# A change to a kernel

A Trainium2 kernel in Tile. Each change is traced through the code before it is run; then its result is given, and at the end why.

## The kernel

This version passes the check below. Lines that stand in the diff are not repeated here, as marked.

~~~python
from contextlib import ExitStack
import concourse.bass as bass
import concourse.tile as tile
from concourse import mybir
from concourse._compat import with_exitstack
F32 = mybir.dt.float32
AF = mybir.ActivationFunctionType
ALU = mybir.AluOpType
PSUM = bass.MemoryType.PSUM
NL = 4
C = 64
K = 3
EPS = 1e-8
SCALE = 1.0 / float((C * K**2) ** 0.5)
BLUR2 = [x / 32.0 for x in (1.0, 6.0, 15.0, 20.0, 15.0, 6.0, 1.0)]
@with_exitstack
def kernel_body(
    ctx: ExitStack,
# ... lines 19 to 37 stand in the diff
    H = L // 2
    HB = B // 2
# ... lines 40 to 192 stand in the diff
                    src = wd[c if r == 0 else 1 - c]
                    nc.tensor.matmul(
                        ps[cols, r, k * C : (k + K) * C],
                        woi[rows, 2, k, :],
                        src[rows, :],
                        start=(k == 0),
                        stop=(k == K - 1),
                        skip_group_check=True,
                    )
        st = []
        for r in range(2):
            t = s_pool.tile([P, 5, C], F32, tag="S", name=f"S{q}_{r}")
            nc.scalar.activation(
                t.rearrange("c a o -> c (a o)"),
                ps[:, r, : 5 * C],
                AF.Copy,
                scale=tB[:, q, r : r + 1],
# ... lines 210 to 218 stand in the diff
            else:
                a, lo, m = slice(1, 4, 2), (e + 3) // 2, 2
            for r, rows in enumerate(HALF):
                for c, cols in enumerate(HALF):
                    src = st[c if r == 0 else 1 - c]
                    nc.tensor.matmul(
                        ps[cols, r, lo * C : (lo + m) * C],
                        E[rows, e + 2, :],
                        src[rows, a, :],
                        start=(n == 0),
                        stop=(n == 8),
                        skip_group_check=True,
                    )
        rt = []
        for r in range(2):
            t = r_pool.tile([P, 7, C], F32, tag="R", name=f"R{q}_{r}")
            nc.scalar.activation(
                t.rearrange("c t o -> c (t o)"), ps[:, r, : 7 * C], AF.Copy, scale=tC[:, q, r : r + 1]
# ... lines 237 to 245 stand in the diff
                wf_pool.tile([P, 3, 2, K * C], F32, tag="H", name=f"H{q}"),
            )
        W, H_ = Wq[q]
        for i, cl in enumerate(classes):
            for k in range(K):
                gs = [g for g in range(K) if 0 <= 3 * g + cl - k <= 6]
                lo, hi = 3 * gs[0] + cl - k, 3 * gs[-1] + cl - k + 1
                for r, rows in enumerate(HALF):
                    for c, cols in enumerate(HALF):
                        nc.tensor.matmul(
                            ps[cols, r, (K * i + gs[0]) * C : (K * i + gs[-1] + 1) * C],
                            woi[rows, 0, k, :],
                            rt[c][rows, lo:hi:3, :],
                            start=(k == 0),
                            stop=(k == K - 1),
                            skip_group_check=True,
                        )
        for i, cl in enumerate(classes):
            for r in range(2):
                nc.scalar.activation(
                    W[:, r, cl].rearrange("c g o -> c (g o)"),
                    ps[:, r, K * i * C : K * (i + 1) * C],
# ... lines 268 to 337 stand in the diff
                for c, cols in enumerate(HALF):
                    nc.tensor.matmul(
                        ps[r][cols, : HB * n].rearrange("c (b j) -> c b j", j=n),
                        wio[rows, 0, k, :],
                        Xs0[c][rows, :, k : k + n],
                        start=(k == 0),
                        stop=(k == K - 1),
                    )
# ... lines 346 to 357 stand in the diff
                    odd = part if c == 0 else 1 - part
                    tap = 2 * i + odd
                    col = 2 - i + (c + part if c else 0)
                    nc.tensor.matmul(
                        ps[r][cols, : HB * n].rearrange("c (b j) -> c b j", j=n),
                        g1[rows, tap, :],
                        Ye[c][rows, :, col : col + n],
                        start=(i == 0),
                        stop=(i == K - 1),
                    )
        for h in range(2):
            bs = slice(h * HB, (h + 1) * HB)
            v = ps[h][:, : HB * n].rearrange("c (b j) -> c b j", j=n)
            dst = Ue[h][:, :, 1 + part : 10 : 2]
            nc.vector.tensor_tensor(dst, v, spread(a1[:, bs], n), op=ALU.mult)
    def ends1_bias():
        for h in range(2):
            bs = slice(h * HB, (h + 1) * HB)
            dst = Ue[h][:, :, 1:10]
            nc.vector.scalar_tensor_tensor(
                dst, spread(b1s[:, bs], 9), 2.0, dst, op0=ALU.mult, op1=ALU.add
            )
            for rows, col in ((T, 1), (Bo, 9)):
                dst = Ue[h][rows, :, col]
                nc.vector.scalar_tensor_tensor(
                    dst, b1s[rows, bs], -0.25, dst, op0=ALU.mult, op1=ALU.add
# ... lines 384 to 390 stand in the diff
                    nc.tensor.matmul(
                        ps[r][cols, : HB * n].rearrange("c (b j) -> c b j", j=n),
                        wio[rows, 2, k, :],
                        Ue[c][rows, :, k + r : k + r + n],
                        start=(k == 0),
                        stop=(k == K - 1),
                    )
        for s in range(2):
            v = ps[s][:, : HB * n].rearrange("c (b j) -> c b j", j=n)
# ... lines 400 to 406 stand in the diff
                    lo = i + 2 * c
                    nc.tensor.matmul(
                        ps[r][cols, : HB * n].rearrange("c (b j) -> c b j", j=n),
                        g3[rows, i, :],
                        Ve[c][rows, :, lo : lo + 2 * n - 1 : 2],
                        start=(i == 0),
                        stop=(i == 5),
                    )
        for h in range(2):
            bs = slice(h * HB, (h + 1) * HB)
            v = ps[h][:, : HB * n].rearrange("c (b j) -> c b j", j=n)
            nc.vector.tensor_tensor(Oe[:, bs], v, spread(dm[:, 3, bs], n), op=ALU.mult)
        nc.vector.scalar_tensor_tensor(
            Oe[T], Oe[T], bb[T, 3:4], Xe[T, :, 1:4], op0=ALU.add, op1=ALU.add
        )
# ... lines 422 to 588 stand in the diff
    from concourse.bass_utils import run_bass_kernel_spmd
    x, cond, wts, bs, mw, mb = (
        np.asarray(a)
# ... lines 592 to 608 stand in the diff
    for name, a in ins.items():
        a = np.ascontiguousarray(a)
        arrays[f"in_{name}"] = a
        args.append(
            nc.dram_tensor(f"in_{name}", a.shape, mybir.dt.from_np(a.dtype), kind="ExternalInput").ap()
        )
    args.append(nc.dram_tensor("out_0", x.shape, F32, kind="ExternalOutput").ap())
    with tile.TileContext(nc) as tc:
        kernel_body(tc, *args)
    r = run_bass_kernel_spmd(nc, [arrays], core_ids=[0])
    return r.results[0]["out_0"]
~~~

## The check

Each version is built for the chip and then run in the instruction-level simulator with its race detector on. The run must end, and the outputs must be finite and agree with the reference within bounds. A version can fail by a data race, a semaphore race, a deadlock, NaN or inf, wrong values, a read of memory that it has not written, or a refusal by the build. The simulator fills memory that was never written with NaN and refuses most reads of bytes that still belong to an earlier tile. Tile gives a tile its slot at its first write; tiles of one tag take their slots in the order in which the code first writes them, while other ready work may be reordered; a deadlock over slots is found when the kernel is built.

## Change 1, to the kernel above

~~~diff
--- before.py
+++ after.py
@@ -19,19 +19,13 @@
     tc: tile.TileContext,
     x: bass.AP,
     x_ends: bass.AP,
-    style_t: bass.AP,
-    w_io: bass.AP,
-    w_oi: bass.AP,
-    w1_rev: bass.AP,
-    bias_t: bass.AP,
-    mw_t: bass.AP,
-    mb_t: bass.AP,
-    ident: bass.AP,
+    params_s: bass.AP,
+    params_io: bass.AP,
+    params_oi: bass.AP,
     out: bass.AP,
 ):
     nc = tc.nc
     B, _, L = x.shape
-    S = style_t.shape[0]
     P = 128
     NP = B // 2
     NQ = B // 4
@@ -40,153 +34,132 @@
     NT = 9
     T, Bo = slice(0, C), slice(C, P)
     HALF = (T, Bo)
+    nc_v, nc_a, nc_g = nc.vector, nc.scalar, nc.gpsimd
+    ctx.enter_context(tc.manual_schedule())
     const = ctx.enter_context(tc.tile_pool(name="const", bufs=1))
     setup = ctx.enter_context(tc.tile_pool(name="setup", bufs=2))
     wd_pool = ctx.enter_context(tc.tile_pool(name="wd_pool", bufs=4))
     s_pool = ctx.enter_context(tc.tile_pool(name="s_pool", bufs=4))
     r_pool = ctx.enter_context(tc.tile_pool(name="r_pool", bufs=4))
     wf_pool = ctx.enter_context(tc.tile_pool(name="wf_pool", bufs=3))
-    tpool = ctx.enter_context(tc.tile_pool(name="tpool", bufs=3))
+    tpool = ctx.enter_context(tc.tile_pool(name="tpool", bufs=4))
     mpool = ctx.enter_context(tc.tile_pool(name="mpool", bufs=2))
     gpool = ctx.enter_context(tc.tile_pool(name="gpool", bufs=2))
     opool = ctx.enter_context(tc.tile_pool(name="opool", bufs=4))
     ps_conv = ctx.enter_context(tc.tile_pool(name="ps_conv", bufs=2, space=PSUM))
     ps_w = ctx.enter_context(tc.tile_pool(name="ps_w", bufs=1, space=PSUM))
     ps_y = ctx.enter_context(tc.tile_pool(name="ps_y", bufs=1, space=PSUM))
-    styT = const.tile([S, B], F32, name="styT")
-    nc.sync.dma_start(styT, style_t)
-    mwT = const.tile([S, NL, 2, C], F32, name="mwT")
-    mb = const.tile([P, NL], F32, name="mb")
-    bb = const.tile([P, NL], F32, name="bb")
-    wio = const.tile([P, NL, K, C], F32, name="wio")
-    woi = const.tile([P, NL, K, C], F32, name="woi")
-    w1r = const.tile([P, K, C], F32, name="w1r")
-    idn = const.tile([P, C], F32, name="idn")
-    for h, rows in enumerate(HALF):
-        nc.scalar.dma_start(mwT[:, :, h, :], mw_t)
-        nc.scalar.dma_start(wio[rows], w_io)
-        nc.sync.dma_start(mb[rows], mb_t)
-        nc.sync.dma_start(bb[rows], bias_t)
-    for h, rows in enumerate(HALF):
-        nc.scalar.dma_start(woi[rows], w_oi)
-        nc.scalar.dma_start(w1r[rows], w1_rev)
-        nc.scalar.dma_start(idn[rows], ident)
+    NM = NL * 2 * C
+    par_s = const.tile([P, NM + B + 2 * NL], F32, name="par_s")
+    par_io = const.tile([P, (NL + 1) * K * C], F32, name="par_io")
+    par_oi = const.tile([P, NL * K * C + C], F32, name="par_oi")
+    nc.sync.dma_start(par_s, params_s)
+    nc.scalar.dma_start(par_io, params_io)
+    nc.sync.dma_start(par_oi, params_oi)
+    mwT = par_s[:, :NM].rearrange("s (l c) -> s l c", l=NL)
+    styT = par_s[:, NM : NM + B]
+    mb = par_s[:, NM + B : NM + B + NL]
+    bb = par_s[:, NM + B + NL :]
+    wio = par_io[:, : NL * K * C].rearrange("i (l k o) -> i l k o", l=NL, k=K)
+    w1r = par_io[:, NL * K * C :].rearrange("i (k o) -> i k o", k=K)
+    woi = par_oi[:, : NL * K * C].rearrange("o (l k i) -> o l k i", l=NL, k=K)
+    idn = par_oi[:, NL * K * C :]
     NX = 6
     Xs = [const.tile([P, L + 4], F32, name=f"X{i}") for i in range(NX)]
     def load(p):
-        src = x[2 * p : 2 * p + 2].rearrange("s c l -> (s c) l")
-        nc.sync.dma_start(Xs[p % NX][:, 1 : L + 1], src)
+        if p < NP:
+            src = x[2 * p : 2 * p + 2].rearrange("s c l -> (s c) l")
+            nc.sync.dma_start(Xs[p % NX][:, 1 : L + 1], src)
+    one = const.tile([P, 1], F32, name="one")
+    E = const.tile([P, NT, C], F32, name="E")
+    nc_v.memset(one, 1.0)
+    nc_v.memset(E, 0.0)
+    nc_a.activation(one, one, AF.Sqrt)
+    for X in Xs:
+        nc_g.memset(X[:, 0:1], 0.0)
+        nc_g.memset(X[:, L + 1 : L + 4], 0.0)
+    for p in range(3):
+        load(p)
     Xe = const.tile([P, B, 8], F32, name="Xe")
-    nc.gpsimd.memset(Xe[T, :, 0:1], 0.0)
-    nc.gpsimd.memset(Xe[Bo, :, 7:8], 0.0)
-    nc.sync.dma_start(Xe[T, :, 1:8], x_ends[0])
-    nc.sync.dma_start(Xe[Bo, :, 0:7], x_ends[1])
-    for X in Xs:
-        nc.gpsimd.memset(X[:, 0:1], 0.0)
-        nc.gpsimd.memset(X[:, L + 1 : L + 4], 0.0)
-    for p in range(4):
-        load(p)
     def unit(pool, name):
         return pool.tile([P, 2, 512], F32, tag="u", name=name)
-    def wps(name):
-        return unit(ps_conv, name)[:, 0, :]
-    def two(name):
-        u = unit(ps_conv, name)
-        return [u[:, 0, :], u[:, 1, :]]
+    ORDER = (2, 3, 1, 0)
     sc = const.tile([P, NL, B], F32, name="sc")
+    ssq = const.tile([P, NL, B], F32, name="ssq")
+    var = const.tile([P, NL, B], F32, name="var")
     dm = const.tile([P, NL, B], F32, name="dm")
-    for l in range(NL):
-        pt = wps(f"ps_s{l}")
-        nc.tensor.matmul(
-            pt[:, :B], mwT[:, l].rearrange("s h c -> s (h c)"), styT, start=True, stop=True
-        )
-        nc.vector.tensor_scalar(
-            sc[:, l, :], pt[:, :B], mb[:, l : l + 1], SCALE, op0=ALU.add, op1=ALU.mult
-        )
     wsq = const.tile([P, NL, K, C], F32, name="wsq")
-    nc.vector.tensor_mul(wsq, wio, wio)
-    q2 = const.tile([P, NL, 2, C], F32, name="q2")
-    nc.vector.tensor_add(q2[:, :, 0, :], wsq[:, :, 0, :], wsq[:, :, 1, :])
-    nc.vector.tensor_add(q2[:, :, 0, :], q2[:, :, 0, :], wsq[:, :, 2, :])
-    nc.vector.tensor_copy(q2[:, :, 1, :], q2[:, :, 0, :])
-    ssq = const.tile([P, NL, B], F32, name="ssq")
-    nc.vector.tensor_mul(ssq, sc, sc)
-    var = const.tile([P, NL, B], F32, name="var")
-    for l in range(NL):
-        pt = wps(f"ps_d{l}")
-        nc.tensor.matmul(
-            pt[:, :B],
-            q2[:, l].rearrange("i h o -> i (h o)"),
-            ssq[:, l, :],
-            start=True,
-            stop=True,
-        )
-        nc.vector.tensor_scalar(var[:, l, :], pt[:, :B], 0.5, EPS, op0=ALU.mult, op1=ALU.add)
-    nc.scalar.activation(dm, var, AF.Sqrt)
-    nc.vector.reciprocal(dm, dm)
+    mbs = const.tile([P, NL], F32, name="mbs")
+    nc_v.tensor_scalar_mul(mbs, mb, SCALE)
+    ps = unit(ps_conv, "psM")
+    for l in ORDER:
+        nc.tensor.matmul(ps[:, 0, l * B : (l + 1) * B], mwT[:, l], styT, start=True, stop=True)
+    for l in ORDER:
+        v = ps[:, 0, l * B : (l + 1) * B]
+        nc_a.activation(ssq[:, l, :], v, AF.Square, bias=mbs[:, l : l + 1], scale=SCALE)
+        nc_v.tensor_scalar(sc[:, l, :], v, mb[:, l : l + 1], SCALE, op0=ALU.add, op1=ALU.mult)
+    psV = unit(ps_conv, "psV")
+    for l in ORDER:
+        nc_a.activation(wsq[:, l], wio[:, l], AF.Square)
+        for k in range(K):
+            for cols in HALF:
+                nc.tensor.matmul(
+                    psV[cols, 0, l * B : (l + 1) * B],
+                    wsq[T, l, k, :],
+                    ssq[T, l, :],
+                    start=(k == 0),
+                    stop=(k == K - 1),
+                )
+    def table(name, src, two, mul=None, scale=None):
+        t = const.tile([P, NQ, 2], F32, name=name)
+        for rows, sel in zip(HALF, two):
+            sel = sel if isinstance(sel, tuple) else (sel,)
+            n = 2 // len(sel)
+            for i, s in enumerate(sel):
+                v, m = (
+                    z if z is None else z.rearrange("c (q s) -> c q s", s=4)[rows, :, s]
+                    for z in (src, mul)
+                )
+                dst = t[rows, :, n * i : n * (i + 1)]
+                if mul is None:
+                    nc_v.tensor_scalar(dst, v, 1.0 if scale is None else scale, None, op0=ALU.mult)
+                else:
+                    nc_v.tensor_mul(dst, v, m)
+        return t
+    def blur(i, j):
+        for b in range(i, j):
+            dst = E[:, b : b + K, :]
+            nc_v.scalar_tensor_tensor(dst, w1r, BLUR2[b], dst, op0=ALU.mult, op1=ALU.add)
     nw = const.tile([P, NL, B], F32, name="nw")
-    nc.vector.tensor_mul(nw, dm, dm)
-    nc.vector.tensor_mul(nw, nw, var)
-    nc.vector.tensor_scalar(nw, nw, -0.5, 1.5, op0=ALU.mult, op1=ALU.add)
-    nc.vector.tensor_mul(dm, dm, nw)
-    Da = const.tile([P, B], F32, name="Da")
-    Db = const.tile([P, B], F32, name="Db")
-    Dc = const.tile([P, B], F32, name="Dc")
-    nc.vector.tensor_mul(Da, sc[:, 3, :], dm[:, 2, :])
-    nc.vector.tensor_mul(Db, sc[:, 2, :], sc[:, 1, :])
-    nc.vector.tensor_mul(Dc, dm[:, 1, :], dm[:, 0, :])
-    def table(name, src, pairs):
-        t = const.tile([P, NQ, 2], F32, name=name)
-        v = src.rearrange("c (q s) -> c q s", s=4)
-        for j, two in enumerate(pairs):
-            for rows, s in zip(HALF, two):
-                nc.gpsimd.tensor_copy(t[rows, :, j], v[rows, :, s])
-        return t
-    tA = table("tA", Da, ((0, 1), (3, 2)))
-    tD = table("tD", dm[:, 3, :], ((0, 1), (3, 2)))
-    tB = table("tB", Db, ((0, 3), (2, 1)))
-    tC = table("tC", Dc, ((0, 2), (1, 3)))
-    t0 = table("t0", sc[:, 0, :], ((0, 1), (2, 3)))
-    t0h = const.tile([P, NQ, 2], F32, name="t0h")
-    nc.gpsimd.tensor_scalar_mul(t0h, t0, 0.5)
-    ones = const.tile([P, P], F32, name="ones")
-    nc.gpsimd.memset(ones, 0.0)
-    nc.gpsimd.memset(ones[T, :C], 1.0)
-    nc.gpsimd.memset(ones[Bo, C:], 1.0)
-    D3 = {}
-    def spread_d3(i):
-        n = 8
-        dg = setup.tile([P, n, C], F32, tag="dg", name=f"dg{i}")
-        d = tD.rearrange("c q j -> c (q j)")[:, n * i : n * (i + 1)]
-        nc.vector.tensor_tensor(
-            dg,
-            idn[:, None, :].to_broadcast([P, n, C]),
-            d[:, :, None].to_broadcast([P, n, C]),
-            op=ALU.mult,
-        )
-        ps = unit(ps_w, f"psD{i}")[:, 0, :]
-        nc.tensor.matmul(ps, ones, dg.rearrange("c n o -> c (n o)"), start=True, stop=True)
-        D3[i] = setup.tile([P, n, C], F32, tag="D3", name=f"D3_{i}")
-        nc.scalar.copy(D3[i].rearrange("c n o -> c (n o)"), ps)
-    E = const.tile([P, NT, C], F32, name="E")
-    nc.vector.memset(E, 0.0)
-    for b, f in enumerate(BLUR2):
-        dst = E[:, b : b + K, :]
-        nc.vector.scalar_tensor_tensor(dst, w1r, f, dst, op0=ALU.mult, op1=ALU.add)
+    def demod(ls):
+        v, y, n = var[:, ls], dm[:, ls], nw[:, ls]
+        src = psV[:, 0, :].rearrange("c (l b) -> c l b", l=NL)[:, ls]
+        nc_v.tensor_scalar(v, src, EPS, None, op0=ALU.add)
+        nc_a.activation(n, v, AF.Sqrt)
+        nc_v.reciprocal(y, n)
+        nc_v.tensor_mul(n, y, v)
+        nc_v.scalar_tensor_tensor(n, n, -0.5, y, op0=ALU.mult, op1=ALU.mult)
+        nc_v.scalar_tensor_tensor(y, n, 1.5, y, op0=ALU.add, op1=ALU.mult)
+    blur(0, 4)
+    demod(slice(2, 3))
+    ALT, DOWN = slice(0, 4, 2), (slice(3, 4), slice(1, 2))
+    tA = table("tA", sc[:, 3, :], (slice(0, 4, 3), slice(1, 3)), mul=dm[:, 2, :])
+    tB = table("tB", sc[:, 2, :], (ALT, DOWN), mul=sc[:, 1, :])
     w3 = wio[:, 3]
     Wq = {}
     chain = {}
-    def stage1(q):
+    def scale3(q):
         wd = []
         for j in range(2):
-            t = wd_pool.tile([P, K, C], F32, tag="wd", name=f"wd{q}_{j}")
-            n = 2 * (q % 4) + j
-            d3 = D3[q // 4][:, n : n + 1, :].to_broadcast([P, K, C])
-            nc.vector.scalar_tensor_tensor(
-                t, w3, tA[:, q, j : j + 1], d3, op0=ALU.mult, op1=ALU.mult
-            )
-            wd.append(t.rearrange("c k o -> c (k o)"))
-        ps = unit(ps_w, f"psS{q}")
+            t = wd_pool.tile([P, K * C], F32, tag="wd", name=f"wd{q}_{j}")
+            nc_a.activation(
+                t, w3.rearrange("c k o -> c (k o)"), AF.Copy, scale=tA[:, q, j : j + 1]
+            )
+            wd.append(t)
+        chain[q] = wd
+    def stage1(q, pool=None):
+        wd = chain[q]
+        ps = unit(pool or ps_w, f"psS{q}")
         for k in range(K):
             for r, rows in enumerate(HALF):
                 for c, cols in enumerate(HALF):
@@ -210,9 +183,9 @@
             )
             st.append(t)
         chain[q] = st
-    def stage2(q):
+    def stage2(q, pool=None):
         st = chain[q]
-        ps = unit(ps_w, f"psR{q}")
+        ps = unit(pool or ps_w, f"psR{q}")
         for n, e in enumerate((-2, -1, 0, 1, 2, 3, 4, 5, 6)):
             if e % 2 == 0:
                 a, lo, m = slice(0, 5, 2), e // 2 + 1, 3
@@ -237,9 +210,9 @@
             )
             rt.append(t)
         chain[q] = rt
-    def stage3(q, classes):
+    def stage3(q, classes, pool=None):
         rt = chain[q]
-        ps = unit(ps_w, f"psW{q}_{classes[0]}")
+        ps = unit(pool or ps_w, f"psW{q}_{classes[0]}")
         if q not in Wq:
             Wq[q] = (
                 wf_pool.tile([P, 2, K, K, C], F32, tag="Wf", name=f"Wf{q}"),
@@ -268,70 +241,183 @@
                     AF.Copy,
                     scale=(t0h if cl == 0 else t0)[:, q, r : r + 1],
                 )
-        if 1 in classes:
-            b1 = W[:, :, 1, 1, :]
-            nc.vector.tensor_add(b1, b1, idn[:, None, :].to_broadcast([P, 2, C]))
-        if 2 in classes:
-            chain.pop(q)
-            a, b, c = (W[:, :, cl].rearrange("c r g o -> c r (g o)") for cl in range(3))
-            h1, h2, h3 = (H_[:, i] for i in range(3))
-            nc.vector.scalar_tensor_tensor(h2, a, 2.0, c, op0=ALU.mult, op1=ALU.add)
-            nc.vector.tensor_add(h1, h2, b)
-            nc.vector.scalar_tensor_tensor(h3, c, 3.0, h2, op0=ALU.mult, op1=ALU.add)
-            nc.vector.tensor_sub(h2, h2, b)
-            nc.vector.scalar_tensor_tensor(h3, b, 2.0, h3, op0=ALU.mult, op1=ALU.add)
-    def even(name, src):
-        t = const.tile([P, HB], F32, name=name)
-        nc.gpsimd.tensor_copy(t[T], src[T, :HB])
-        nc.gpsimd.tensor_copy(t[Bo], src[Bo, HB:])
-        return t
-    a1 = const.tile([P, B], F32, name="a1")
-    b1s = const.tile([P, B], F32, name="b1s")
-    c0f = const.tile([P, B], F32, name="c0f")
-    c2f = const.tile([P, B], F32, name="c2f")
-    nc.gpsimd.tensor_copy(a1, Db)
-    nc.gpsimd.tensor_scalar_mul(b1s, sc[:, 2, :], bb[:, 1:2])
-    nc.gpsimd.tensor_scalar_mul(c0f, dm[:, 1, :], bb[:, 0:1])
-    nc.gpsimd.tensor_scalar_mul(c2f, sc[:, 3, :], bb[:, 2:3])
-    a0, c0 = even("a0", Dc), even("c0", c0f)
-    a2, c2 = even("a2", Da), even("c2", c2f)
-    def blurred(src, k1, k3, name):
-        lo = setup.tile([P, K, C], F32, tag="lo", name=f"lo_{name}")
-        hi = setup.tile([P, K, C], F32, tag="hi", name=f"hi_{name}")
-        nc.gpsimd.tensor_scalar_mul(lo, src, k1)
-        nc.gpsimd.tensor_scalar_mul(hi, src, k3)
-        g = const.tile([P, 6, C], F32, name=f"g_{name}")
-        nc.gpsimd.tensor_copy(g[:, 0, :], lo[:, 0, :])
-        nc.gpsimd.tensor_add(g[:, 1, :], hi[:, 0, :], lo[:, 1, :])
-        nc.gpsimd.tensor_add(g[:, 2, :], hi[:, 0, :], hi[:, 1, :])
-        nc.gpsimd.tensor_add(g[:, 2, :], g[:, 2, :], lo[:, 2, :])
-        nc.gpsimd.tensor_add(g[:, 3, :], hi[:, 1, :], hi[:, 2, :])
-        nc.gpsimd.tensor_add(g[:, 3, :], g[:, 3, :], lo[:, 0, :])
-        nc.gpsimd.tensor_add(g[:, 4, :], hi[:, 2, :], lo[:, 1, :])
-        nc.gpsimd.tensor_copy(g[:, 5, :], lo[:, 2, :])
-        return g
-    g1 = blurred(woi[:, 1], 0.25, 0.75, "up")
-    g3 = blurred(wio[:, 3], 0.125, 0.375, "down")
+    def residual(q):
+        b1 = Wq[q][0]
+        for r in range(2):
+            v = b1[:, r, 1, 1, :]
+            nc_v.scalar_tensor_tensor(v, idn, t3[:, q, r : r + 1], v, op0=ALU.mult, op1=ALU.add)
+    def combine(q):
+        W, H_ = Wq[q]
+        chain.pop(q)
+        a, b, c = (W[:, :, cl].rearrange("c r g o -> c r (g o)") for cl in range(3))
+        h1, h2, h3 = (H_[:, i] for i in range(3))
+        nc_v.scalar_tensor_tensor(h2, a, 2.0, c, op0=ALU.mult, op1=ALU.add)
+        nc_v.tensor_add(h1, h2, b)
+        nc_v.scalar_tensor_tensor(h3, c, 3.0, h2, op0=ALU.mult, op1=ALU.add)
+        nc_v.tensor_sub(h2, h2, b)
+        nc_v.scalar_tensor_tensor(h3, b, 2.0, h3, op0=ALU.mult, op1=ALU.add)
+    NB = 170
+    NJ = 2 * NB + 2
+    HO = 3 * NB
+    Ts = {}
+    Gs = {}
+    part = {}
+    SLOT = {0: 0, 4: 1, 1: 2, 2: 3, 3: 4}
+    Y = ps_y.tile([P, 2, 512], F32, name="Y")
+    def first_group():
+        for s, rows in enumerate(HALF):
+            for cols in HALF:
+                nc.tensor.matmul(
+                    Y[cols, s, :], idn[rows, :], Xs[0][rows, :512], start=True, stop=True
+                )
+    Yv = Y[:, :, : 3 * NB].rearrange("c s (i j) -> c s i j", i=3)
+    def at(buf, i):
+        return buf[:, i : i + 3 * NJ - 2 : 3]
+    def pre1(p):
+        if p >= NP:
+            return
+        X = Xs[p % NX]
+        Ts[p] = t = tpool.tile([P, 5, NJ], F32, tag="T", name=f"T{p}")
+        Gs[p] = g = gpool.tile([P, 3 * NJ + 1], F32, tag="G", name=f"G{p}")
+        n = 3 * NJ + 1
+        nc_v.scalar_tensor_tensor(
+            g, X[:, :n], -2.0, X[:, 1 : n + 1], op0=ALU.mult, op1=ALU.add
+        )
+        nc_g.tensor_add(t[:, 2], at(g, 2), at(g, 1))
+        nc_g.tensor_sub(t[:, 3], at(g, 2), at(g, 1))
+    def pre2(p):
+        if p >= NP:
+            return
+        X, t, g = Xs[p % NX], Ts[p], Gs.pop(p)
+        def both(i):
+            v = at(g, i)
+            return bass.AP(v.tensor, v.offset, [list(v.ap[0]), [1, 2], [3, NJ]])
+        nc_v.tensor_sub(t[:, 4], at(X, 3), at(X, 1))
+        nc_v.tensor_sub(t[:, 0:2], both(2), both(0))
+        load(p + NX)
+    def product(p, m, ps):
+        W, H_ = Wq[p // 2]
+        r0 = p % 2
+        for g in range(3):
+            for s, rows in enumerate(HALF):
+                for h, cols in enumerate(HALF):
+                    if m in (0, 4):
+                        w = W[rows, r0, m // 2, g, :]
+                    else:
+                        w = H_[rows, m - 1, r0, g * C : (g + 1) * C]
+                    j = NB * h + g
+                    nc.tensor.matmul(
+                        ps[cols, s, :],
+                        w,
+                        Ts[p][rows, SLOT[m], j : j + NB],
+                        start=(g == 0 and m not in (0, 4)),
+                        stop=(g == 2),
+                        skip_group_check=True,
+                    )
+    def m_tile(tag, p, shape=(2, NB)):
+        return mpool.tile([P, *shape], F32, tag=tag, name=f"{tag}_{p}")
+    def convA(p, between=None):
+        if p >= NP:
+            if between:
+                between()
+            return
+        ps = unit(ps_conv, f"psA{p}")
+        m = [ps[:, :, i * NB : (i + 1) * NB] for i in range(3)]
+        product(p, 1, m[0])
+        product(p, 2, m[1])
+        if between:
+            between()
+        product(p, 3, m[2])
+        m1 = m_tile("m1", p)
+        m3 = m_tile("m3", p, (2, 2, NB))
+        nc_a.activation(m1, m[0], AF.Copy, scale=-0.5)
+        nc_a.activation(m3[:, :, 0, :], m[2], AF.Copy, scale=1.0 / 6.0)
+        nc_a.activation(m3[:, :, 1, :], m[2], AF.Copy, scale=4.0 / 6.0)
+        part[p] = (m1, m[1], m3)
+    def seed(p):
+        if p >= NP:
+            return
+        m1, m2, m3 = part.pop(p)
+        u, v = m_tile("u", p), m_tile("v", p)
+        nc_v.scalar_tensor_tensor(u, m2, -1.0 / 6.0, m1, op0=ALU.mult, op1=ALU.add)
+        nc_v.scalar_tensor_tensor(v, m2, 1.0 / 6.0, m1, op0=ALU.mult, op1=ALU.add)
+        nc_v.tensor_add(Yv[:, :, 0::2, :], u[:, :, None, :].to_broadcast([P, 2, 2, NB]), m3)
+        nc_v.scalar_tensor_tensor(
+            Yv[:, :, 1, :], m3[:, :, 0, :], 2.0, v, op0=ALU.mult, op1=ALU.add
+        )
+    def convB(p):
+        product(p, 0, Yv[:, :, 0, :])
+        product(p, 4, Yv[:, :, 2, :])
+        Ts.pop(p)
+        o = opool.tile([P, 2, HO], F32, tag="o", name=f"o{p}")
+        for s in range(2):
+            b = 2 * p + s
+            nc_a.activation(
+                o[:, s, :].rearrange("c (j i) -> c i j", i=3),
+                Yv[:, s],
+                AF.Identity,
+                bias=oc[:, b : b + 1],
+                scale=dm[:, 3, b : b + 1],
+            )
+        for h, rows in enumerate(HALF):
+            dst = out[2 * p : 2 * p + 2, :, 3 + HO * h : 3 + HO * (h + 1)]
+            nc.sync.dma_start(dst.rearrange("s c l -> c s l"), o[rows])
+    def two(name):
+        u = unit(ps_w, name)
+        return [u[:, 0, :], u[:, 1, :]]
+    Xm = const.tile([P, B, 8], F32, name="Xm")
+    Xs0 = [Xm[:, :HB], Xm[:, HB:]]
+    a1, b1s, c0f, c2f, Da = (
+        const.tile([P, B], F32, name=n) for n in ("a1", "b1s", "c0f", "c2f", "Da")
+    )
+    a0, c0, a2, c2 = (const.tile([P, HB], F32, name=n) for n in ("a0", "c0", "a2", "c2"))
+    g1 = const.tile([P, 6, C], F32, name="g1")
+    g3 = const.tile([P, 6, C], F32, name="g3")
     Ye = [const.tile([P, HB, 8], F32, name=f"Ye{s}") for s in range(2)]
     Ue = [const.tile([P, HB, 11], F32, name=f"Ue{s}") for s in range(2)]
     Ve = [const.tile([P, HB, 12], F32, name=f"Ve{s}") for s in range(2)]
     Oe = const.tile([P, B, 3], F32, name="Oe")
-    for t in Ye:
-        nc.gpsimd.memset(t[:, :, 0:1], 0.0)
-        nc.gpsimd.memset(t[:, :, 7:8], 0.0)
-    for t in Ue:
-        nc.gpsimd.memset(t[:, :, 0:1], 0.0)
-        nc.gpsimd.memset(t[:, :, 10:11], 0.0)
-    for t in Ve:
-        nc.gpsimd.memset(t[:, :, 0:2], 0.0)
-        nc.gpsimd.memset(t[:, :, 10:12], 0.0)
+    def vectors():
+        nc_v.tensor_mul(a1, sc[:, 2, :], sc[:, 1, :])
+        nc_v.tensor_mul(Da, sc[:, 3, :], dm[:, 2, :])
+        nc_v.tensor_scalar(c0f, dm[:, 1, :], bb[:, 0:1], None, op0=ALU.mult)
+        nc_v.tensor_scalar(b1s, sc[:, 2, :], bb[:, 1:2], None, op0=ALU.mult)
+        nc_v.tensor_scalar(c2f, sc[:, 3, :], bb[:, 2:3], None, op0=ALU.mult)
+    def zeros():
+        for t in Ye:
+            nc_g.memset(t[:, :, 0:1], 0.0)
+            nc_g.memset(t[:, :, 7:8], 0.0)
+        for t in Ue:
+            nc_g.memset(t[:, :, 0:1], 0.0)
+            nc_g.memset(t[:, :, 10:11], 0.0)
+        for t in Ve:
+            nc_g.memset(t[:, :, 0:2], 0.0)
+            nc_g.memset(t[:, :, 10:12], 0.0)
+        nc_g.memset(g1, 0.0)
+        nc_g.memset(g3, 0.0)
+    def blurred(g, src, k1, k3):
+        for b, f in enumerate((k1, k3, k3, k1)):
+            dst = g[:, b : b + K, :]
+            nc_v.scalar_tensor_tensor(dst, src, f, dst, op0=ALU.mult, op1=ALU.add)
+    def ends_setup0():
+        nc_v.tensor_tensor(Xm, Xe, spread(sc[:, 0, :], 8), op=ALU.mult)
+        for rows, bs in ((T, slice(0, HB)), (Bo, slice(HB, B))):
+            nc_v.tensor_mul(a0[rows], dm[rows, 1, bs], dm[rows, 0, bs])
+            nc_v.tensor_copy(c0[rows], c0f[rows, bs])
+    def ends_setup1():
+        blurred(g1, woi[:, 1], 0.25, 0.75)
+    def ends_setup2():
+        blurred(g3, wio[:, 3], 0.125, 0.375)
+        for rows, bs in ((T, slice(0, HB)), (Bo, slice(HB, B))):
+            nc_v.tensor_copy(a2[rows], Da[rows, bs])
+            nc_v.tensor_copy(c2[rows], c2f[rows, bs])
     def spread(t, n):
         return t[:, :, None].to_broadcast([P, t.shape[1], n])
     def scaled(dst, v, a, c, n):
         nc.vector.tensor_tensor(dst, v, spread(a, n), op=ALU.mult)
-        nc.gpsimd.tensor_tensor(dst, dst, spread(c, n), op=ALU.add)
+        nc.vector.tensor_tensor(dst, dst, spread(c, n), op=ALU.add)
     def ends0():
-        ps = two("psY")
+        ps = two("psEY")
         n = 6
         for k in range(K):
             for r, rows in enumerate(HALF):
@@ -346,12 +432,9 @@
         for s in range(2):
             v = ps[s][:, : HB * n].rearrange("c (b j) -> c b j", j=n)
             scaled(Ye[s][:, :, 1 : 1 + n], v, a0, c0, n)
-    Xm = const.tile([P, B, 8], F32, name="Xm")
-    nc.vector.tensor_tensor(Xm, Xe, spread(sc[:, 0, :], 8), op=ALU.mult)
-    Xs0 = [Xm[:, :HB], Xm[:, HB:]]
     def ends1(part):
         n = 5 - part
-        ps = two(f"psU{part}")
+        ps = two(f"psEU{part}")
         for i in range(K):
             for r, rows in enumerate(HALF):
                 for c, cols in enumerate(HALF):
@@ -384,7 +467,7 @@
                 )
     def ends2():
         n = 8
-        ps = two("psV")
+        ps = two("psEV")
         for k in range(K):
             for r, rows in enumerate(HALF):
                 for c, cols in enumerate(HALF):
@@ -400,7 +483,7 @@
             scaled(Ve[s][:, :, 2 : 2 + n], v, a2, c2, n)
     def ends3():
         n = 3
-        ps = two("psO")
+        ps = two("psEO")
         for i in range(6):
             for r, rows in enumerate(HALF):
                 for c, cols in enumerate(HALF):
@@ -422,167 +505,114 @@
         nc.vector.scalar_tensor_tensor(
             Oe[Bo], Oe[Bo], bb[Bo, 3:4], Xe[Bo, :, 4:7], op0=ALU.add, op1=ALU.add
         )
+    def ends_store(i):
+        bs = slice(i * (B // 4), (i + 1) * (B // 4))
+        for rows, ls in ((T, slice(0, 3)), (Bo, slice(L - 3, L))):
+            nc.sync.dma_start(out[bs, :, ls].rearrange("b c j -> c b j"), Oe[rows, bs])
     oc = const.tile([P, B], F32, name="oc")
-    def constant():
-        w1s = setup.tile([P, C], F32, tag="ws", name="w1s")
-        w2s = setup.tile([P, C], F32, tag="ws2", name="w2s")
-        w3s = setup.tile([P, C], F32, tag="ws3", name="w3s")
-        for t, w in ((w1s, woi[:, 1]), (w2s, wio[:, 2]), (w3s, wio[:, 3])):
-            nc.gpsimd.tensor_add(t, w[:, 0, :], w[:, 1, :])
-            nc.gpsimd.tensor_add(t, t, w[:, 2, :])
-        cur = c0f
-        for l, (w, scale, add, f) in enumerate(
-            ((w1s, a1, b1s, 2.0), (w2s, Da, c2f, 1.0), (w3s, dm[:, 3, :], None, 1.0))
-        ):
-            ps = wps(f"psC{l}")
+    cur = {0: c0f}
+    CONST = (
+        (woi[:, 1], a1, b1s, 2.0),
+        (wio[:, 2], Da, c2f, 1.0),
+        (wio[:, 3], dm[:, 3, :], None, 1.0),
+    )
+    def constant(l):
+        w, scale, add, f = CONST[l]
+        ps = unit(ps_w, f"psC{l}")[:, 0, :B]
+        for k in range(K):
             for cols in HALF:
-                nc.tensor.matmul(ps[cols, :B], w[T, :], cur[T, :], start=True, stop=True)
-            nxt = oc if add is None else setup.tile([P, B], F32, tag=f"cc{l}", name=f"cc{l}")
-            nc.vector.tensor_mul(nxt, ps[:, :B], scale)
-            if add is None:
-                nc.vector.tensor_scalar(nxt, nxt, bb[:, 3:4], None, op0=ALU.add)
-            else:
-                nc.vector.scalar_tensor_tensor(nxt, add, f, nxt, op0=ALU.mult, op1=ALU.add)
-            cur = nxt
-    NB = 170
-    NJ = 2 * NB + 2
-    HO = 3 * NB
-    Ts = {}
-    part = {}
-    SLOT = {0: 0, 4: 1, 1: 2, 2: 3, 3: 4}
-    Y = ps_y.tile([P, 2, 512], F32, name="Y")
-    for s, rows in enumerate(HALF):
-        for cols in HALF:
-            nc.tensor.matmul(
-                Y[cols, s, :], idn[rows, :], Xs[0][rows, :512], start=True, stop=True
-            )
-    Yv = Y[:, :, : 3 * NB].rearrange("c s (i j) -> c s i j", i=3)
-    def pre(p):
-        X = Xs[p % NX]
-        t = tpool.tile([P, 5, NJ], F32, tag="T", name=f"T{p}")
-        g = gpool.tile([P, 3 * NJ + 1], F32, tag="G", name=f"G{p}")
-        n = 3 * NJ + 1
-        nc.vector.scalar_tensor_tensor(
-            g, X[:, :n], -2.0, X[:, 1 : n + 1], op0=ALU.mult, op1=ALU.add
-        )
-        def at(buf, i):
-            return buf[:, i : i + 3 * NJ - 2 : 3]
-        def both(i):
-            v = at(g, i)
-            return bass.AP(v.tensor, v.offset, [list(v.ap[0]), [1, 2], [3, NJ]])
-        nc.vector.tensor_sub(t[:, 0:2], both(2), both(0))
-        nc.vector.tensor_add(t[:, 2], at(g, 2), at(g, 1))
-        nc.vector.tensor_sub(t[:, 3], at(g, 2), at(g, 1))
-        nc.vector.tensor_sub(t[:, 4], at(X, 3), at(X, 1))
-        Ts[p] = t
-    def product(p, m, ps):
-        W, H_ = Wq[p // 2]
-        r0 = p % 2
-        for g in range(3):
-            for s, rows in enumerate(HALF):
-                for h, cols in enumerate(HALF):
-                    if m in (0, 4):
-                        w = W[rows, r0, m // 2, g, :]
-                    else:
-                        w = H_[rows, m - 1, r0, g * C : (g + 1) * C]
-                    j = NB * h + g
-                    nc.tensor.matmul(
-                        ps[cols, s, :],
-                        w,
-                        Ts[p][rows, SLOT[m], j : j + NB],
-                        start=(g == 0 and m not in (0, 4)),
-                        stop=(g == 2),
-                        skip_group_check=True,
-                    )
-    def m_tile(tag, p, shape=(2, NB)):
-        return mpool.tile([P, *shape], F32, tag=tag, name=f"{tag}_{p}")
-    def convA(p):
-        ps = unit(ps_conv, f"psA{p}")
-        m = [ps[:, :, i * NB : (i + 1) * NB] for i in range(3)]
-        for i in range(3):
-            product(p, i + 1, m[i])
-        m1, u, v = (m_tile(n, p) for n in ("m1", "u", "v"))
-        m3 = m_tile("m3", p, (2, 2, NB))
-        for s in range(2):
-            b = 2 * p + s
-            nc.scalar.activation(
-                m1[:, s, :], m[0][:, s, :], AF.Identity, bias=oc[:, b : b + 1], scale=-0.5
-            )
-        nc.scalar.activation(m3[:, :, 0, :], m[2], AF.Copy, scale=1.0 / 6.0)
-        nc.scalar.activation(m3[:, :, 1, :], m[2], AF.Copy, scale=4.0 / 6.0)
-        nc.vector.scalar_tensor_tensor(u, m[1], -1.0 / 6.0, m1, op0=ALU.mult, op1=ALU.add)
-        nc.vector.scalar_tensor_tensor(v, m[1], 1.0 / 6.0, m1, op0=ALU.mult, op1=ALU.add)
-        part[p] = (m3, u, v)
-    def seed(p):
-        m3, u, v = part.pop(p)
-        nc.vector.tensor_add(
-            Yv[:, :, 0::2, :], u[:, :, None, :].to_broadcast([P, 2, 2, NB]), m3
-        )
-        nc.vector.scalar_tensor_tensor(
-            Yv[:, :, 1, :], m3[:, :, 0, :], 2.0, v, op0=ALU.mult, op1=ALU.add
-        )
-    def convB(p):
-        product(p, 0, Yv[:, :, 0, :])
-        product(p, 4, Yv[:, :, 2, :])
-        Ts.pop(p)
-        o = opool.tile([P, 2, HO + 4], F32, tag="o", name=f"o{p}")
-        nc.scalar.copy(o[:, :, 3 : 3 + HO].rearrange("c s (j i) -> c s i j", i=3), Yv)
-        bs = slice(2 * p, 2 * p + 2)
-        nc.gpsimd.tensor_copy(o[T, :, 0:3], Oe[T, bs, :])
-        nc.gpsimd.tensor_copy(o[Bo, :, HO + 1 : HO + 4], Oe[Bo, bs, :])
-        nc.sync.dma_start(
-            out[bs, :, : HO + 3].rearrange("s c l -> c s l"), o[T, :, : HO + 3]
-        )
-        nc.sync.dma_start(
-            out[bs, :, HO + 3 :].rearrange("s c l -> c s l"), o[Bo, :, 3 : HO + 4]
-        )
-    spread_d3(0)
+                nc.tensor.matmul(
+                    ps[cols], w[T, k, :], cur[l][T, :], start=(k == 0), stop=(k == K - 1)
+                )
+        if add is None:
+            nc_v.tensor_mul(oc, ps, scale)
+            nc_v.tensor_scalar(oc, oc, bb[:, 3:4], None, op0=ALU.add)
+        else:
+            nxt = setup.tile([P, B], F32, tag="cc", name=f"cc{l}")
+            nc_v.tensor_mul(nxt, ps, scale)
+            nc_v.scalar_tensor_tensor(nxt, add, f, nxt, op0=ALU.mult, op1=ALU.add)
+            cur[l + 1] = nxt
+    scale3(0)
     stage1(0)
-    constant()
-    ends0()
+    blur(4, 7)
+    demod(slice(0, 2))
+    tC = table("tC", dm[:, 1, :], (slice(0, 2), slice(2, 4)), mul=dm[:, 0, :])
+    scale3(1)
+    stage1(1, ps_conv)
     stage2(0)
-    ends1(0)
-    ends1(1)
-    ends1_bias()
+    TWO = (ALT, slice(1, 4, 2))
+    t0 = table("t0", sc[:, 0, :], TWO)
+    t0h = table("t0h", sc[:, 0, :], TWO, scale=0.5)
+    demod(slice(3, 4))
+    t3 = table("t3", dm[:, 3, :], TWO, mul=var[:, 3, :])
+    first_group()
+    pre1(0)
+    pre2(0)
+    stage2(1, ps_conv)
     stage3(0, (0, 1))
-    pre(0)
-    ends2()
-    stage3(0, (2,))
-    stage1(1)
-    ends3()
-    stage2(1)
-    pre(1)
+    residual(0)
+    stage3(0, (2,), ps_conv)
+    combine(0)
+    scale3(2)
     stage3(1, (0, 1))
+    stage3(1, (2,), ps_conv)
+    pre1(1)
+    pre2(1)
+    vectors()
+    stage1(2)
     convA(0)
+    pre1(2)
     seed(0)
-    stage3(1, (2,))
+    pre2(2)
+    constant(0)
+    residual(1)
+    combine(1)
+    nc.sync.dma_start(Xe, x_ends)
+    zeros()
+    EXTRA = {
+        1: (ends_setup0, None),
+        2: (ends_setup1, ends0),
+        3: (ends_setup2, lambda: ends1(0)),
+        4: (None, lambda: ends1(1)),
+        5: (ends1_bias, None),
+        6: (None, ends2),
+        7: (None, ends3),
+        8: (lambda: ends_store(0), None),
+        9: (lambda: ends_store(1), None),
+        10: (lambda: ends_store(2), None),
+        11: (lambda: ends_store(3), None),
+    }
     for q in range(NQ):
         p = 2 * q
-        more = q + 2 < NQ
-        for i in (4, 5):
-            if p + i < NP:
-                load(p + i)
-        convA(p + 1)
-        if more:
-            if q % 4 == 2:
-                spread_d3((q + 2) // 4)
-            stage1(q + 2)
+        c, s = q + 2, q + 3
+        extra, on_pe = EXTRA.get(q, (None, None))
+        pre1(p + 3)
+        if q == 0:
+            on_pe = lambda: constant(1)
+        convA(p + 1, on_pe)
+        if q == 0:
+            constant(2)
+        if c < NQ:
+            stage2(c)
         convB(p)
-        if q + 1 < NQ:
-            pre(p + 2)
-        if more:
-            stage2(q + 2)
         seed(p + 1)
-        if q + 1 < NQ:
-            convA(p + 2)
-        if more:
-            stage3(q + 2, (0, 1))
+        if s < NQ:
+            scale3(s)
+        if c < NQ:
+            stage3(c, (0, 1))
+        pre2(p + 3)
+        convA(p + 2, (lambda: stage3(c, (2,))) if c < NQ else None)
+        if s < NQ:
+            stage1(s)
+        if c < NQ:
+            residual(c)
+            combine(c)
         convB(p + 1)
-        if q + 1 < NQ:
-            pre(p + 3)
-            seed(p + 2)
-        if more:
-            stage3(q + 2, (2,))
+        pre1(p + 4)
+        seed(p + 2)
+        pre2(p + 4)
+        if extra:
+            extra()
 def kernel(x, cond_512, L0_cond_weights, L0_cond_biases, L0_cond_mod_w, L0_cond_mod_b):
     import numpy as np
     import concourse.bacc as bacc
@@ -592,17 +622,39 @@
         for a in (x, cond_512, L0_cond_weights, L0_cond_biases, L0_cond_mod_w, L0_cond_mod_b)
     )
     L = x.shape[2]
+    zero = np.zeros_like(x[:, :, :1])
+    ends = np.stack(
+        [np.concatenate(e, 2) for e in ((zero, x[:, :, :7]), (x[:, :, L - 7 :], zero))]
+    )
+    twice = lambda a: np.concatenate([a, a], 0)
+    flat = lambda a: a.reshape(C, -1)
+    mod = mw.transpose(2, 0, 1)
     ins = {
         "x": x,
-        "x_ends": np.stack([x[:, :, :7], x[:, :, L - 7 :]]).transpose(0, 2, 1, 3),
-        "style_t": cond.T,
-        "w_io": wts.transpose(2, 0, 3, 1),
-        "w_oi": wts.transpose(1, 0, 3, 2),
-        "w1_rev": wts[1].transpose(1, 2, 0)[:, ::-1],
-        "bias_t": bs.T,
-        "mw_t": mw.transpose(2, 0, 1),
-        "mb_t": mb.T,
-        "ident": np.eye(C, dtype=np.float32),
+        "x_ends": ends.transpose(0, 2, 1, 3).reshape(2 * C, -1, 8),
+        "params_s": np.concatenate(
+            [
+                np.stack([mod, mod], 2).reshape(mod.shape[0], -1),
+                cond.T,
+                twice(mb.T),
+                twice(bs.T),
+            ],
+            1,
+        ),
+        "params_io": twice(
+            np.concatenate(
+                [
+                    flat(wts.transpose(2, 0, 3, 1)),
+                    flat(wts[1].transpose(1, 2, 0)[:, ::-1]),
+                ],
+                1,
+            )
+        ),
+        "params_oi": twice(
+            np.concatenate(
+                [flat(wts.transpose(1, 0, 3, 2)), np.eye(C, dtype=np.float32)], 1
+            )
+        ),
     }
     nc = bacc.Bacc("TRN2", target_bir_lowering=False, num_devices=1)
     arrays, args = {}, []
~~~

### Trace

1. The diff, hunk by hunk.
 - Arguments: ten parameter tensors become `params_s`, `params_io` and `params_oi`.
 - Setup: `tc.manual_schedule()`, three packed parameter tiles with views, `tpool` from 3 to 4 slots, first loads from `range(4)` to `range(3)`, setup sums in `psM` and `psV`, the new `demod`, `blur` and `scale3`, and a rewritten `table`.
 - Stages 1 to 3: an optional pool (`ps_w` or `ps_conv`).
 - Main parts: `residual` and `combine` split out; `pre` becomes `pre1` and `pre2`, with the refill of `Xs` inside `pre2`; `convA`, `seed` and `convB` are rewritten.
 - Ends: PSUM moves to `ps_w`, and `ends_store` writes the edges straight to `out`.
 - Driver and host: a new order with `EXTRA`, and packed host arrays.

2. PSUM space. A unit `[P, 2, 512]` in F32 is 4096 bytes, two banks. `ps_conv` has 2 slots, `ps_w` has 1 and `ps_y` has 1, so 4 + 2 + 2 = 8 banks. That fits exactly, as before.

3. `psM` puts four single matmuls with `start=True` side by side in one bank. Does a later start destroy an earlier product? The Trainium skill's PSUM page says that a first matmul clears written-bits over the bank and its quadrants, not the data. Each group is complete in one matmul, so the products stay.

4. `psV` accumulates three k for each l. The two `cols` halves interleave, but they lie in different quadrants, and each l is complete before the next starts. No open group loses its bits. Contraction uses `wsq[T, l, k, :]` and `ssq[T, l, :]`, both on partitions 0 to 63.

5. Slots of `ps_conv`: `psM`, `psV`, `psS1`, then `psR1`. `psS1` takes the slot of `psM`, whose readers came earlier. `psR1` needs a free slot; the last reader of `psV`, `demod(slice(3, 4))`, stands before `stage2(1, ps_conv)`, and so do the readers of `psS1`. No cycle there. In the loop, `psA{p}` lives until `seed(p)`. At q = 0, `convA(1)` follows `seed(0)`; `stage3(c, (2,))` inside `convA(p + 2)` uses `ps_w`, so it asks for no `ps_conv` slot.

6. Other rings. `T`: at q = 0, tiles 0, 1, 2 exist and `pre1(3)` takes the fourth; `pre1(4)` follows `convB(0)`, which frees the first. At a middle trip, q = 4, `pre1(11)` joins 8, 9, 10: four again. `G`: `pre2` pops each before the second next `pre1`. `Wf` and `H` have 3 slots: q, q+1 and q+2 at `stage3(c, (0, 1))`. `wd`, `S` and `R` hold two q at a time in 4 slots. These rings close.

7. Constants before use. `t0`, `t0h` and `t3` are built before `stage3(0, (0, 1))` and `residual(0)`. `t3` multiplies by `var[:, 3, :]`, which `demod(slice(3, 4))` has just written. `oc` is written by `constant(2)` before `convB(0)`. `spread` is defined before the first call that uses it. `Xe` arrives before `ends_setup0`.

8. Who fills each `Xs` buffer? `NX = 6`, and the six tiles are allocated once. The Pool memsets write only `X[:, 0:1]` and `X[:, L + 1 : L + 4]`. Columns 1 to L come from `load`. The first trips are

   `for p in range(3):` / `load(p)`

   giving pairs 0, 1, 2 in buffers 0, 1, 2. The only other call is `load(p + NX)` at the end of `pre2(p)`:
   - `pre2(0)` loads pair 6 into buffer 0.
   - `pre2(1)` loads pair 7 into buffer 1.
   - `pre2(2)` loads pair 8 into buffer 2.

   Is there a call for pairs 3, 4 and 5? The old ones, `range(4)` and `load(p + i)`, are removed. The driver prints no other call, and the omitted stretches of the kernel either stand in the diff or are printed as stage code. No call loads 3, 4 or 5.

9. First reader of buffer 3. In the loop at q = 0, p = 0, `pre1(p + 3)` is `pre1(3)`. The guard `if p >= NP: return` does not stop it: the `EXTRA` keys run to 11 for the edge stores, so NP is well above 3. It sets `X = Xs[3]` and runs

   `nc_v.scalar_tensor_tensor(g, X[:, :n], -2.0, X[:, 1 : n + 1], ...)`

   with n = 3·342 + 1 = 1027. This reads columns 0 to 1027, of which 1 to L have no writer. Buffer 3 is first loaded by `pre2(3)`, through `load(9)`, which stands after this read in the code and must also wait for it. So the read meets unwritten bytes on every schedule. Buffers 4 and 5 meet the same fate in `pre1(4)` and `pre1(5)`.

10. Could the memory hold something legitimate? `Xs` tiles are in `const`, each with its own name and one buffer, so no pair's data is there. The simulator's fill makes those columns NaN, and G3 carries them into T3, `psA3` and the output of pair 3.

11. The edge stores. The old slices give L = (HO + 3) + (HO + 1) = 513 + 511 = 1024. The new main store for h = 1 writes columns 513 to 1022, while `ends_store` writes 1021 to 1023. Columns 1021 and 1022 are written twice. The edge value must land last, because the interior formula ignores the intermediate padding there. With B = 48, quarter 3 is stored at q = 11 after its `convB` calls are issued; with B = 64, pairs 24 to 31 would be stored later and overwrite it. B is not printed. The DMA page states that two DMAs through one engine are not ordered, so even the first case rests on an added wait. This is a second possible fault, later in the run than step 9.

12. Engines. The new Pool work touches SBUF only: `t`, `g` and memsets. PSUM operands go to ScalarE and VectorE, and each VectorE instruction takes at most one of them; `m3`, `u`, `v` and `m1` are in SBUF. No refusal is visible.

13. Weighing. The missing loads of pairs 3, 4 and 5 are certain and met at the first loop trip, before any edge store. The forecast is a failure by reading `Xs[3]` columns that nothing has written, which the NaN fill exposes. The doubled columns of `out` rank second, since they depend on B and on ordering of the DMAs.

Verdict before the run: it reads memory that it has not written, or goes out of bounds (chance of passing: 3 in 100).

### Result

The version read memory that it had not written, or went out of bounds.

~~~text
RuntimeError: Attempt to read data for sbuf tensor X3_105 (id: 12) accessed memory that's partially uninitialized
~~~

## Trying a fix

Steps 8 and 9 of the trace found this fault. The message's `X3_105` is `Xs[3]`; "partially uninitialized" fits its padding, written by memsets, beside columns 1 to L, which no load filled before `pre1(3)`. The number 105 and id 12 are the tool's labels. Buffers 4 and 5 share the slip.

~~~diff
--- before.py
+++ after.py
@@ -79,5 +79,5 @@
         nc_g.memset(X[:, 0:1], 0.0)
         nc_g.memset(X[:, L + 1 : L + 4], 0.0)
-    for p in range(3):
+    for p in range(NX):
         load(p)
     Xe = const.tile([P, B, 8], F32, name="Xe")
~~~

The loop now fills all six buffers, and `pre2` refills each from pair 6 on, so every pair has one load before its reader. No tile or byte is added. The remaining risk is the double write of output columns 1021 and 1022: the last `EXTRA` key 11 suggests NQ = 12, likely B = 48, where each edge store follows its main stores. With B = 64 the values would be wrong. Chance of passing: 87 in 100.

The patched version passed the check.

The run confirms that filling buffers 3 to 5 removes the refusal; the patched version was not run on a chip. The patch cures the fault and gives up only the change's three-pair start: pairs 3 to 5 are loaded in setup too. Loads of them in the driver, before `pre1(3)`, would also do. The forecast's B = 48 is a guess from the `EXTRA` keys, which the pass does not prove.

## Why change 1 failed

The rule comes from the check's statement: a version can fail by a read of memory that it has not written. A ring refilled at distance `NX` needs the first `NX` indices loaded by other calls, each before its own first reader.

Before the change, `range(4)` loaded pairs 0 to 3, and the driver's `load(p + i)` for i in (4, 5) added pairs 4 and 5 at q = 0.

On a chip (not run) pairs 3, 4 and 5 would be computed from bytes that are not their input, so their outputs would be wrong there too.

The trace in hindsight. Steps 8 and 9 decided it and hold.

Step 13 is false in "which the NaN fill exposes": the run stopped at a refused read of partly uninitialized bytes, so the NaN path of step 10 was not reached.

Step 11's doubled columns 1021 and 1022 also stand in the patched version, whose outputs agreed with the reference within bounds; that settles neither the values in these two columns nor a chip's ordering. Its B = 48 and B = 64 cases rest on an unprinted B.

Step 1 is false in "ten parameter tensors": the diff removes eight, `style_t`, `w_io`, `w_oi`, `w1_rev`, `bias_t`, `mw_t`, `mb_t` and `ident`. Nothing later in the trace rests on that count.

To carry over. When a refill is moved to a fixed distance `p + NX` inside a ring of `NX` buffers, check that other loads, in setup or in the driver, cover all `NX` indices below the first refill, each before its first reader. List every index loaded before comparing it with the first reader.
